# A change to a kernel

A Trainium2 kernel in raw Bass. Each change is traced through the code before it is run; then its result is given, and at the end why.

## The inputs

From the reference program:

~~~python
kernel_name = 'mk_vit_tower_cls_d1_tok_img1024_r4_c0a0ec'
~~~

The reference program's inputs, by name, type and shape:

~~~text
x: float32 [128, 3, 64, 64]
cls_tok: float32 [1, 1, 256]
L0_tok_W: float32 [256, 768]
L0_tok_b: float32 [256]
L0_tok_pos_emb: float32 [16, 256]
L0_attn_wq: float32 [256, 256]
L0_attn_wk_a: float32 [64, 256]
L0_attn_wk_b: float32 [256, 64]
L0_attn_wv_a: float32 [64, 256]
L0_attn_wv_b: float32 [256, 64]
L0_attn_wo: float32 [256, 256]
L0_ffn_Wq: float32 [256, 1024]
L0_ffn_bq: float32 [1024]
L0_ffn_Wk: float32 [256, 1024]
L0_ffn_bk: float32 [1024]
L0_ffn_Wv: float32 [256, 1024]
L0_ffn_bv: float32 [1024]
L0_ffn_Wr: float32 [256, 16]
L0_ffn_br: float32 [16]
L0_ffn_Wo: float32 [256, 256]
L0_ffn_bo: float32 [256]
~~~

## The kernel

This version passes the check below. Parts that the changes do not touch are left out, as marked.

~~~python
from contextlib import ExitStack
import concourse.bass as bass
from concourse import mybir
ALU = mybir.AluOpType
ACT = mybir.ActivationFunctionType
AX_X = mybir.AxisListType.X
F32 = mybir.dt.float32
F16 = mybir.dt.float16
I32 = mybir.dt.int32
P = 128
B = 128
D = 256
KT = D // P
NPATCH = 16
NTOK = NPATCH + 1
PDIM = 768
PKT = PDIM // P
NH1, HD1 = 16, 16
NE, HD2 = 16, 64
NSLOT = 4
EPS = 1e-5
BANK = 512
QROW = 32
IPG = P // QROW
NGRP = B // IPG
CHUNKS = [[0]] + [[4 * c + 1 + i for i in range(4)] for c in range(NPATCH // 4)]
UG = 2
UI = UG * IPG
NU = NGRP // UG
HH = NH1 // 2
ROWH = HH * NTOK
TP = IPG
NTILE = (B * NSLOT + NE * (TP - 1)) // TP
GR = 7
GU = 2 * GR
PU = GU * TP
NV = NTILE // GU
NPAIR = NTILE * TP
assert NV * GU == NTILE
TCOL = TP * NTOK
SLOTS = 3 * GR
HEAD_BITS = 4
PACKED = 4
WORDS = -(-GU // PACKED)
WHEAD = 2 * KT * 192
PITCH = NTOK * HD2
VCOL = HD2 + 2
XS, WS = 16.0, 64.0
QUADS = 2.0 ** 25
CONSTS = {}
_at = 0
CST_FIRST = 0
for _name, _n in (("ident", P), ("own_head", HH), ("even", 1), ("odd", 1), ("eps", 1), ("eps_scaled", 1), ("cos", D), ("sin", D),
                  ("before", P), ("one", P), ("tri", NE * NE), ("tile_starts", B // TP), ("pair", NPAIR),
# ... lines 55 to 57 left out
    if _name == "sin":
        CST_FIRST = _at
NCONST = _at
def free(ap, *dims):
    return bass.AP(ap.tensor, ap.offset, [tuple(ap.ap[0])] + [tuple(d) for d in dims])
def flat(ap):
    return ap.rearrange("p a b -> p (a b)")
def build(nc, a, out, pair_rows):
    with ExitStack() as ctx:
        wsplit = nc.dram_tensor("wsplit", (NE, P, WHEAD), F16, kind="Internal").ap()
        def sb(name, cols, dt=F32):
            return ctx.enter_context(nc.sbuf_tensor(name, [P, cols], dt))
        def sem(name):
            return ctx.enter_context(nc.semaphore(name))
        r1 = sb("r1", 2 * 2 * UI * ROWH + NGRP * D)
        xT = r1[:, 0:4 * PKT * 512].rearrange("p (c k n) -> p c k n", c=4, k=PKT)
        kx = r1[:, 0:4 * UI * ROWH].rearrange("p (u f n) -> p u f n", u=2, f=2)
        v1 = r1[:, 4 * UI * ROWH:].rearrange("p (g d) -> p g d", g=NGRP)
        _half = NTOK * D // 2
        xh = r1[:, 0:_half].bitcast(F16).rearrange("p (n d) -> p n d", n=NTOK)
        xl = r1[:, _half:2 * _half].bitcast(F16).rearrange("p (n d) -> p n d", n=NTOK)
        _bd = 2 * _half
        bd = r1[:, _bd:_bd + 2 * GU * TCOL].bitcast(F16).rearrange("p (u x g n) -> p u x g n", u=2, x=2, g=GU)
        _og = _bd + 2 * GU * TCOL
        og = r1[:, _og:_og + NSLOT * NTOK * HD2].rearrange("p (s n) -> p s n", s=NSLOT)
        og2 = r1[:, 0:NTOK * D].rearrange("p (n d) -> p n d", n=NTOK)
        wst = r1[:, 0:4 * 1536].rearrange("p (s n) -> p s n", s=4)
        r2 = sb("r2", 6144)
        tokw = r2[:, 0:PKT * D].rearrange("p (k d) -> p k d", k=PKT)
        xn = r2[:, 1536:1536 + 8 * D].rearrange("p (r d) -> p r d", r=8)
        xnT = r2[:, 3584:3584 + 2 * KT * 512].rearrange("p (u k n) -> p u k n", u=2, k=KT)
        latk = r2[:, 5632:6144]
        _o2 = 2 * GU * VCOL
        v2 = r2[:, 0:_o2].bitcast(F16).rearrange("p (u x g d) -> p u x g d", u=2, x=2, g=GU)
        o2 = r2[:, _o2:_o2 + 1792].rearrange("p (u g d) -> p u g d", u=2, g=GU)
# ... lines 93 to 151 left out
        shift = sb("shift", NTOK)
        xs = sb("xs", 2 * D)[:, :].rearrange("p (u d) -> p u d", u=2)
        mx = sb("mx", 2 * 32)[:, :].rearrange("p (u b) -> p u b", u=2)
        rs = sb("rs", 2 * 32)[:, :].rearrange("p (u b) -> p u b", u=2)
        rinv = sb("rinv", 2 * 32)[:, :].rearrange("p (u b) -> p u b", u=2)
        odd_part = sb("odd_part", 2 * 136)[:, :].rearrange("p (f n) -> p f n", f=2)
        msumT = sb("msumT", KT * P)[:, :].rearrange("p (k n) -> p k n", k=KT)
        rt = r2[:, 2048:3584]
        warm = sb("warm", 1)
        idx = sb("idx", NSLOT, I32)
        heads = sb("heads", WORDS * NV, I32)
        ps = ctx.enter_context(nc.psum_tensor("ps", [P, 8 * BANK], F32))
        def bank(i, lo=0, hi=BANK):
            return ps[:, i * BANK + lo:i * BANK + hi]
        def const(name):
            lo, hi = CONSTS[name]
            return cst[:, lo:hi]
        ident = const("ident")
        ld = {n: sem(f"ld_{n}") for n in
# ... lines 171 to 245 left out
        route = sem("route")
        mask_ready = sem("mask_ready")
        ranks_done = sem("ranks_done")
        compared = sem("compared")
        head_col = sem("head_col")
        head_row = sem("head_row")
        heads_ready = sem("heads_ready")
        pairs_ready = sem("pairs_ready")
        idx_ready = sem("idx_ready")
        hbo_ready = sem("hbo_ready")
        xg_clear = sem("xg_clear")
        fill_done = sem("fill_done")
        fill_act = sem("fill_act")
        fill_dve = sem("fill_dve")
        qk_done = sem("qk_done")
        q2_ready = sem("q2_ready")
        q2_low = sem("q2_low")
        k2_ready = sem("k2_ready")
        k2_low = sem("k2_low")
# ... lines 265 to 271 left out
        mx2_ready = sem("mx2_ready")
        sub2_done = sem("sub2_done")
        exp2_done = sem("exp2_done")
        rinv2_ready = sem("rinv2_ready")
        p2T_ready = sem("p2T_ready")
        pv2_done = sem("pv2_done")
        o2_ready = sem("o2_ready")
        o2_stored = [sem(f"o2_stored{i}") for i in range(2)]
        og_ready = [sem(f"og_ready{s}") for s in range(NSLOT)]
        og2_dve = sem("og2_dve")
        og2_act = sem("og2_act")
        og_turned = sem("og_turned")
        ogT_high = sem("ogT_high")
        ogT_ready = sem("ogT_ready")
        wo2_high = sem("wo2_high")
        wo2_split = sem("wo2_split")
        wo2_done = sem("wo2_done")
        y_ready = sem("y_ready")
        stored = sem("stored")
        def turned_pairs(c):
            return sum(-(-len(x) // 2) for x in CHUNKS[:c + 1])
        NPROJ = 4 * len(CHUNKS)
        HALF_PROJ = NPROJ // 2
        SPREAD = TCOL // 16 * 16
        def rows_of(v, first, rows, lo=0, n=GU):
            return bass.AP(pair_rows.tensor, (v * PU + IPG * lo) * PITCH + first * HD2,
                           [(HD2, rows), (IPG * PITCH, n), (1, HD2)])
        def stores(i):
            return 32 * (len(range(i, NV, 2)) + (i == (NV - 1) % 2))
        LATE = 5 * 16
        FIRST_PART = 3
        def slot_of(t):
            return t % SLOTS
        def part_of(t):
            at, i = divmod(t, GR)
            return at % 3 * 2 + (i >= FIRST_PART)
        def landed(t):
            at, i = divmod(t, GR)
            return 16 * (at // 3 + 1) * (GR - FIRST_PART if i >= FIRST_PART else FIRST_PART)
        def weigh_bank(v, r):
            return 4 if (v, r) == (NV - 1, 1) else 7
        def fill_bank(at):
            return at % 4 if at < NFILL else at % 2
        def turn_bank(k, i):
            return i % 2 if k else i
        def turned_heads(k, i, x):
            lo, n = P * BATCHES[i][0], P * len(BATCHES[i])
            return ogT1[:, i % 2, x, 0:n] if k else ogT0[:, x, lo:lo + n]
        BATCHES = [list(range(n, min(n + 4, NTOK))) for n in range(0, NTOK, 4)]
        WO_BANKS = 6
        OG_FIRST = 4
        NFILL = 8
        FILL_ACT = [0, 2, 4, 6, 7]
        FILL_DVE = [1, 3, 5]
        def fill_tokens(f):
            return (NTOK // 2 + 1) * (f % 2), NTOK // 2 + 1 - f % 2
        block = ctx.enter_context(nc.Block())
        @block.sync
        def _(sp):
            def load(name, dst, src):
                sp.dma_start(dst, src).then_inc(ld[name], 16)
            load("cls", h[:, 0, :], a["cls"].partition_broadcast(P))
            load("tokw", tokw, a["tokw"])
            def patches(i):
                load(f"x0_{i}", xT[:, 0, :, P * i:P * i + P], a["x"][0, :, :, P * i:P * i + P])
# ... lines 337 to 367 left out
            for s in range(4):
                sp.wait_ge(embedded, 4 if s < 2 else 8)
                load(f"w{s}", wst[:, s, :], a["w"][s])
            sp.wait_ge(w_low, 4)
# ... lines 372 to 374 left out
            def heads_of(v):
                _, words = nc.values_load_multi_w_load_instructions(
                    heads[0:1, WORDS * v:WORDS * v + WORDS], engines=(mybir.EngineType.SP,), min_val=0,
                    max_val=NE ** PACKED - 1,
                    skip_runtime_bounds_check_because="four heads of tiles, of four bits each")
                return words
            split_rows = wsplit.rearrange("e p n -> (e p n)")
            def weights_of(words, g):
                head = (words[g // PACKED] >> (HEAD_BITS * (g % PACKED))) % NE
                return split_rows[bass.ds(head * (P * WHEAD), P * WHEAD)].rearrange("(p n) -> p n", p=P)
            def weights_in(words, at):
                if at >= 3:
                    sp.wait_ge(v2_in, at - 2)
                for i in range(GR):
                    t = GR * at + i
                    sp.dma_start(ring[:, slot_of(t), :], weights_of(words, t % GU)).then_inc(head_in[part_of(t)], 16)
            def store_rows(v):
                sp.wait_ge(o2_ready, 2 * (v + 1))
                sp.dma_start(rows_of(v, 0, SPREAD), o2[0:SPREAD, v % 2]).then_inc(o2_stored[v % 2], 16)
                sp.dma_start(rows_of(v, SPREAD, TCOL - SPREAD), o2[SPREAD:TCOL, v % 2]).then_inc(o2_stored[v % 2], 16)
            for v in range(NV):
                words = heads_of(v)
# ... lines 397 to 407 left out
            STORES = ((0, 4), (4, 8), (8, 12), (12, 15), (15, 17))
# ... lines 409 to 413 left out
        def _(pool):
# ... lines 415 to 423 left out
            def bias(n):
                pool.tensor_tensor(h[:, n, :], h[:, n, :], tokb[:, :], ALU.add).then_inc(hb_ready, 1)
            def rotate(w, i):
                pool.tensor_tensor(w[:, 0, :], w[:, 0, :], const("cos"), ALU.mult).then_inc(turning, 1)
                pool.tensor_tensor(w[:, 1, :], w[:, 1, :], const("sin"), ALU.mult).then_inc(turning, 1)
                pool.wait_ge(turning, 2 * i + 2)
                pool.tensor_tensor(w[:, 0, :], w[:, 0, :], w[:, 1, :], ALU.add).then_inc(rotated, 1)
# ... lines 431 to 442 left out
            def expand(u):
                if u >= 2:
                    pool.wait_ge(s_done, u - 1)
                pool.tensor_tensor(
                    free(kx[:, u % 2, 0, :], (ROWH, UI), (NTOK, HH), (1, NTOK)),
                    free(kr[:, 0, UI * NTOK * u:], (NTOK, UI), (0, HH), (1, NTOK)),
                    free(const("own_head"), (0, UI), (1, HH), (0, NTOK)), ALU.mult).then_inc(kx0_ready, 1)
            def normalise(u):
                pool.wait_ge(rinv_ready, u + 1)
                pool.tensor_tensor(p1[:, u % 2, :, 0:NTOK], p1[:, u % 2, :, 0:NTOK],
                                   free(rinv[:, u % 2, :], (1, 32), (0, NTOK)), ALU.mult).then_inc(norm_done, 1)
# ... lines 454 to 463 left out
            def low_half(n):
                pool.wait_ge(xh_ready, n + 1)
                pool.tensor_tensor(xl[:, n, :], xs[:, n % 2, :], xh[:, n, :], ALU.subtract).then_inc(xl_ready, 1)
# ... lines 467 to 469 left out
            def clear_gaps(u):
                pool.memset(free(xg[:, u, 0, NTOK:], (QROW, 2 * KT * PU), (1, 1)), 0.0).then_inc(xg_clear, 1)
                pool.memset(free(xg32[:, u, NTOK // 2 + 1:], (QROW // 2, 2 * KT * PU), (1, QROW // 2 - NTOK // 2 - 1)),
                            0.0).then_inc(xg_clear, 1)
# ... lines 474 to 481 left out
            def add_bias(n):
                pool.tensor_tensor(h[:, n, :], h[:, n, :], bo[:, :], ALU.add).then_inc(hbo_ready, 1)
            def biased(v):
                return min(NTOK, max(0, 2 * (v - 1)))
# ... lines 486 to 504 left out
            def split_high(v):
                pool.wait_ge(k2_twice, min(2 * v + 3, 2 * NV))
                pool.wait_ge(p2T_ready, v + 1)
                if v >= 2:
                    pool.wait_ge(bd_ready, 4 * (v - 1))
                pool.tensor_copy(free(p2Tx[:, v % 2, 0], (QROW, GU), (1, NTOK)),
                                 free(p2T[:, v % 2], (QROW, GU), (1, NTOK))).then_inc(pT_high, 1)
            def split_low(v):
                if v == NV - 2:
                    pool.wait_ge(k2_twice, 2 * NV)
                pool.wait_ge(pT_high, v + 1)
                pool.tensor_tensor(free(p2Tx[:, v % 2, 1], (QROW, GU), (1, NTOK)),
                                   free(p2T[:, v % 2], (QROW, GU), (1, NTOK)),
                                   free(p2Tx[:, v % 2, 0], (QROW, GU), (1, NTOK)), ALU.subtract).then_inc(pT_low, 1)
            def block_diagonal(v, r, x):
                pool.wait_ge(pT_low if x else pT_high, v + 1)
                if v >= 2:
                    pool.wait_ge(pv2_done, 2 * (v - 2) + r + 1)
                pool.tensor_tensor(free(bd[:, v % 2, x, GR * r, :], (TCOL, GR), (NTOK, IPG), (1, NTOK)),
                                   free(p2Tx[:, v % 2, x, GR * r], (QROW, GR), (0, IPG), (1, NTOK)),
                                   free(quad[:, :], (0, GR), (1, IPG), (0, NTOK)), ALU.mult).then_inc(bd_ready, 1)
            pool.wait_ge(made, 2)
            keys_twice(0, 0)
# ... lines 528 to 540 left out
                for n in range(biased(v), biased(v + 1)):
                    add_bias(n)
                keys_twice(v + 1, 0)
            split_high(NV - 2)
            keys_twice(NV - 1, 1)
            split_low(NV - 2)
            for r in range(2):
                for x in range(2):
                    block_diagonal(NV - 2, r, x)
            split_high(NV - 1)
            split_low(NV - 1)
            for x in range(2):
                block_diagonal(NV - 1, 0, x)
            for n in range(biased(NV - 1), NTOK):
                add_bias(n)
            for i in range(2):
                pool.wait_ge(o2_stored[i], stores(i))
            pool.wait_ge(idx_ready, 1)
            for s in range(NSLOT):
                pool.indirect_dma_start(og[:, s, :], None, pair_rows,
                                        bass.IndirectOffsetOnAxis(ap=idx[:, s:s + 1], axis=0))\
                    .then_inc(og_ready[s], 16)
        @block.scalar
        def _(act):
            def turned(c, k):
                i = (turned_pairs(c - 1) if c else 0) + k
                act.wait_ge(xn_turned, i + 1)
                if c >= 2:
                    act.wait_ge(proj_in, 4 * (c - 2) + 2)
                    act.wait_ge(lat_in, c - 1)
                n = min(2, len(CHUNKS[c]) - 2 * k) * P
                nc.scalar.activation(free(xnT[:, c % 2, 0, 2 * P * k:], (512, KT), (1, n)),
                                     free(bank(2 + k), (256, KT), (1, n)), ACT.Copy).then_inc(xnT_ready, 1)
            def project_out(r):
                act.wait_ge(proj_in, r + 1)
                chunk = CHUNKS[r // 4]
                nc.scalar.activation(free((qr if r % 4 < 2 else kr)[:, r % 2, chunk[0]:], (1, len(chunk)), (NTOK, B)),
                                     free(bank(4 + r % 4), (P, len(chunk)), (1, P)), ACT.Copy).then_inc(proj_act, 1)
            act.wait_ge(ld["cst"], 16)
            act.wait_ge(lat_clear, 1)
            def deviation(n):
                act.wait_ge(mv_ready, n + 1)
                nc.scalar.activation(sd[:, n:n + 1], mv[:, n, 1:2], ACT.Sqrt, bias=const("eps")).then_inc(sd_ready, 1)
            def latents_out(c):
                chunk = CHUNKS[c]
                act.wait_ge(lat_in, c + 1)
                for g in range(UG):
                    nc.scalar.activation(
                        free(lat[:, chunk[0] + P * g:], (1, len(chunk)), (QROW * UI, NU), (QROW, IPG)),
                        free(bank(2, g), (P, len(chunk)), (UI, NU), (UG, IPG)), ACT.Copy).then_inc(lat_ready, 1)
            def split_high(s):
                act.wait_ge(ld[f"w{s}"], 16)
                nc.scalar.activation(wring[:, NE // 2 * (s % 2):NE // 2 * (s % 2 + 1), s // 2, 0, :],
                                     wst[:, s, :].rearrange("p (e d) -> p e d", e=NE // 2), ACT.Copy, scale=WS)\
                    .then_inc(w_high, 1)
# ... lines 596 to 617 left out
            act.wait_ge(ld["b"], 4 * 16)
            nc.scalar.activation(wb[:, :], braw[:, 0:P], ACT.Copy, scale=WS).then_inc(b_high, 1)
            project_out(4 * (len(CHUNKS) - 1) + 2)
            def v1_out(r):
                act.wait_ge(v_in, r + 1)
                nc.scalar.activation(free(v1[:, 2 * r, :], (1, BANK)), bank(4 + r % 4), ACT.Copy).then_inc(v_act, 1)
            def expand(u):
                if u >= 2:
                    act.wait_ge(s_done, u - 1)
                for e in range(HH):
                    lo = CONSTS["own_head"][0] + e
                    nc.scalar.activation(free(kx[:, u % 2, 1, e * NTOK:], (ROWH, UI), (1, NTOK)),
                                         free(kr[:, 1, UI * NTOK * u:], (NTOK, UI), (1, NTOK)), ACT.Copy,
                                         scale=cst[:, lo:lo + 1]).then_inc(kx1_ready, 1)
# ... lines 632 to 642 left out
            def odd_heads(u):
                act.wait_ge(pv_done, IPG * (u + 1))
                if u >= 1:
                    act.wait_ge(oT_ready, 2 * u)
                nc.scalar.activation(free(odd_part[:, 0, :], (136, 2), (NTOK, UI), (1, NTOK)),
                                     free(bank(4 + 2 * (u % 2), NTOK), (2 * NTOK, 2), (P, UI), (1, NTOK)),
                                     ACT.Copy, scale=const("odd")).then_inc(odd_ready, 1)
# ... lines 650 to 685 left out
            def fill_out(v, f):
                at = NFILL * v + f
                act.wait_ge(fill_done, at + 1)
                if v >= 2 and f == 0:
                    act.wait_ge(v2_in, 2 * (v - 1))
                    act.wait_ge(qk_done, 2 * (v - 1))
                first, n = fill_tokens(f)
                nc.scalar.activation(free(xg[:, v % 2, f // 2, first:], (QROW, PU), (1, n)),
                                     free(bank(fill_bank(at)), (1, PU), (PU, n)), ACT.Copy).then_inc(fill_act, 1)
            def q_out(v, r):
                act.wait_ge(qk_done, 2 * v + r + 1)
                if v < 2:
                    act.wait_ge(gap_clear, 1)
                else:
                    act.wait_ge(s2_done, 2 * (v - 2) + r + 1)
                    act.wait_ge(q2_low, 2 * (v - 2) + r + 1)
                nc.scalar.activation(free(q2[0:HD2, v % 2, GR * r, :], (P, GR), (QROW, IPG), (1, NTOK)),
                                     free(bank(2 + r)[0:HD2], (TCOL, GR), (NTOK, IPG), (1, NTOK)), ACT.Copy,
                                     scale=1 / (XS * WS)).then_inc(q2_ready, 1)
            def k_high(v, r):
                act.wait_ge(qk_done, 2 * v + r + 1)
                if v >= 2:
                    act.wait_ge(s2_done, 2 * (v - 2) + r + 1)
                    act.wait_ge(k2_twice, 2 * (v - 2) + r + 1)
                lo, n = GR * TCOL * r, GR * TCOL
                nc.scalar.activation(k2[HD2:P, v % 2, lo:lo + n], bank(2 + r, 0, n)[HD2:P], ACT.Copy,
                                     scale=1 / (XS * WS)).then_inc(k2_ready, 1)
            def v_out(v, r):
                act.wait_ge(v2_in, 2 * v + r + 1)
                if v >= 2:
                    act.wait_ge(pv2_done, 2 * (v - 2) + r + 1)
                    act.wait_ge(v2_low, 2 * (v - 2) + r + 1)
                nc.scalar.activation(v2[:, v % 2, 0, GR * r:GR * r + GR, 0:HD2], free(bank(4), (HD2, GR), (1, HD2)), ACT.Copy,
                                     scale=1 / (XS * WS)).then_inc(v2_ready, 1)
            def pick(v):
                act.wait_ge(s2_done, 2 * (v + 1))
                if v >= 2:
                    act.wait_ge(p2T_ready, v - 1)
                for j in range(IPG):
                    rows = slice(QROW * j, QROW * j + QROW)
                    nc.scalar.activation(free(p2[rows, v % 2, 0, :], (GR * QROW, 2), (QROW, GR), (1, NTOK)),
                                         free(bank(5, NTOK * j)[rows], (BANK, 2), (TCOL, GR), (1, NTOK)),
                                         ACT.Copy).then_inc(picked, 1)
            def exponent(v):
                act.wait_ge(sub2_done, v + 1)
                nc.scalar.activation(p2[:, v % 2, :, 0:NTOK], p2[:, v % 2, :, 0:NTOK], ACT.Exp,
                                     scale=HD2 ** -0.5).then_inc(exp2_done, 1)
            for f in FILL_ACT:
                fill_out(0, f)
            for v in range(NV - 1):
# ... lines 736 to 743 left out
                if v == 0:
                    act.wait_ge(slots_turned, 1)
                    nc.scalar.activation(slotsT, bank(7, 0, P)[0:HD2], ACT.Copy).then_inc(slotsT_ready, 1)
                v_out(v, 0)
                fill_out(v + 1, 4)
# ... lines 749 to 763 left out
            for x in range(2):
                act.wait_ge(pT_low if x else pT_high, NV)
                if x == 0:
                    act.wait_ge(pv2_done, 2 * (NV - 2))
                for i in range(IPG):
                    nc.scalar.activation(free(bd[:, (NV - 1) % 2, x, GR, NTOK * i:], (TCOL, GR), (1, NTOK)),
                                         free(p2Tx[:, (NV - 1) % 2, x, GR], (QROW, GR), (1, NTOK)), ACT.Copy,
                                         scale=quad[:, i:i + 1]).then_inc(bd_last, 1)
            act.wait_ge(ld["late"], LATE)
            nc.scalar.activation(free(wo2x[:, 0, 0, :], (1, KT * D)), free(wo2[:, 0, :], (1, KT * D)), ACT.Copy,
                                 scale=WS).then_inc(wo2_high, 1)
            for k in range(KT):
                s = 2 * k + 1
                act.wait_ge(og_ready[s], 16)
                for lo, hi in ((0, OG_FIRST), (OG_FIRST, NTOK)):
                    nc.scalar.activation(free(og2[:, lo, HD2 * s:], (D, hi - lo), (1, HD2)),
                                         free(og[:, s, HD2 * lo:], (HD2, hi - lo), (1, HD2)), ACT.Copy)\
                        .then_inc(og2_act, 1)
                for i, batch in enumerate(BATCHES):
                    e = len(BATCHES) * k + i
                    act.wait_ge(og_turned, e + 1)
                    if k == 1 and i >= 2:
                        act.wait_ge(wo2_done, BATCHES[i - 2][-1] + 1)
                    n = P * len(batch)
                    nc.scalar.activation(turned_heads(k, i, 0), bank(turn_bank(k, i), 0, n), ACT.Copy, scale=XS)\
                        .then_inc(ogT_high, 1)
        @block.vector
        def _(dve):
            dve.memset(ps[:, 0:4 * BANK], 0.0).then_inc(ps_clear, 1)
            def norm_stats(n):
                if n:
                    dve.wait_ge(embedded, n)
                    dve.wait_ge(hb_ready, n)
                    dve.tensor_tensor(h[:, n, :], bank((n - 1) % 2, 0, D), h[:, n, :], ALU.add).then_inc(h_ready, 1)
                    dve.wait_ge(h_ready, n)
                dve.bn_stats(stats[:, n, :], h[:, n, :]).then_inc(st_ready, 1)
                dve.wait_ge(st_ready, n + 1)
                dve.bn_aggr(mv[:, n, :], stats[:, n, :]).then_inc(mv_ready, 1)
            def norm_out(n):
                dve.wait_ge(sd_ready, n + 1)
                dve.reciprocal(rstd[:, n:n + 1], sd[:, n:n + 1]).then_inc(rstd_ready, 1)
                dve.wait_ge(rstd_ready, n + 1)
                if n >= 8:
                    c = (n - 8 + 3) // 4
                    dve.wait_ge(xn_turned, turned_pairs(c))
                dve.tensor_scalar(xn[:, n % 8, :], h[:, n, :], mv[:, n, 0:1], rstd[:, n:n + 1],
                                  ALU.subtract, ALU.mult).then_inc(xn_ready, 1)
            def project_out(r):
                dve.wait_ge(proj_in, r + 1)
                chunk = CHUNKS[r // 4]
                dve.tensor_copy(free((qr if r % 4 < 2 else kr)[:, r % 2, chunk[0]:], (1, len(chunk)), (NTOK, B)),
                                free(bank(4 + r % 4), (P, len(chunk)), (1, P))).then_inc(proj_dve, 1)
            def latents_out(c):
                dve.wait_ge(lat_ready, UG * (c + 1))
                if c >= 1:
                    dve.wait_ge(proj_in, 4 * c)
                chunk = CHUNKS[c]
                dve.tensor_copy(free(latk, (P, len(chunk)), (1, P)),
                                free(lat[:, chunk[0]:], (1, len(chunk)), (QROW, B))).then_inc(latk_ready, 1)
            def split_low(s):
                dve.wait_ge(w_high, s + 1)
                own = slice(NE // 2 * (s % 2), NE // 2 * (s % 2 + 1))
                dve.scalar_tensor_tensor(out=wring[:, own, s // 2, 1, :],
                                         in0=wst[:, s, :].rearrange("p (e d) -> p e d", e=NE // 2), scalar=WS,
                                         in1=wring[:, own, s // 2, 0, :], op0=ALU.mult, op1=ALU.subtract)\
                    .then_inc(w_low, 1)
# ... lines 830 to 854 left out
            dve.scalar_tensor_tensor(out=wb[low_rows, :], in0=braw[low_rows, 0:P], scalar=WS, in1=wb[low_rows, :],
                                     op0=ALU.mult, op1=ALU.subtract).then_inc(b_split, 1)
            def v_out(r):
                dve.wait_ge(v_in, r + 1)
                dve.tensor_copy(free(v1[:, 2 * r, :], (1, BANK)), bank(4 + r % 4)).then_inc(v_dve, 1)
# ... lines 860 to 862 left out
            def scores(u):
                return free(bank(2 * (u % 2)), (BANK, 2), (NTOK, 16), (1, NTOK))
            def soft_in(u):
                dve.wait_ge(s_done, u + 1)
                dve.tensor_reduce(mx[:, u % 2, :], scores(u), AX_X, ALU.max).then_inc(mx_ready, 1)
                dve.wait_ge(mx_ready, u + 1)
                if u >= 2:
                    dve.wait_ge(p1T_ready, u - 1)
                dve.tensor_tensor(free(p1[:, u % 2], (512, 2), (32, 16), (1, NTOK)), scores(u),
                                  free(mx[:, u % 2, :], (16, 2), (1, 16), (0, NTOK)),
                                  ALU.subtract).then_inc(sub_done, 1)
# ... lines 874 to 914 left out
            def residual(n):
                dve.wait_ge(wo1_done, n + 1)
                dve.tensor_tensor(h[:, n, :], bank(n % 4, 0, D), h[:, n, :], ALU.add).then_inc(h2_ready, 1)
            def moments(n):
                dve.wait_ge(h2_ready, n + 1)
                dve.bn_stats(stats[:, NTOK + n, :], h[:, n, :]).then_inc(st2_ready, 1)
            def spread(n):
                dve.wait_ge(st2_ready, n + 1)
                dve.bn_aggr(mv[:, NTOK + n, :], stats[:, NTOK + n, :]).then_inc(mv2_ready, 1)
            def scale(n):
                dve.wait_ge(sd2_ready, n + 1)
                dve.reciprocal(rstd[:, NTOK + n:NTOK + n + 1], sd[:, NTOK + n:NTOK + n + 1]).then_inc(rstd2_ready, 1)
            def shift_of(n):
                dve.wait_ge(rstd2_ready, n + 1)
                dve.scalar_tensor_tensor(out=shift[:, n:n + 1], in0=mv[:, NTOK + n, 0:1], scalar=-1.0,
                                         in1=rstd[:, NTOK + n:NTOK + n + 1], op0=ALU.mult, op1=ALU.mult)\
                    .then_inc(shift_ready, 1)
# ... lines 932 to 942 left out
            dve.wait_ge(made, 3)
            dve.tensor_reduce(sd[:, 0:1], head_part[:, :], AX_X, ALU.add).then_inc(made, 1)
            dve.wait_ge(made, 4)
            dve.wait_ge(bits_placed, PACKED + 2)
            dve.tensor_scalar(head16[:, :], bit_place[:, :], sd[:, 0:1], None, ALU.mult).then_inc(made, 1)
            steps = [0]
            def step(ins):
                steps[0] += 1
                ins.then_inc(route, 1)
                dve.wait_ge(route, steps[0])
# ... lines 953 to 972 left out
            fourth = top[:, NSLOT - 1:NSLOT]
            dve.tensor_scalar(over, dist, fourth, None, ALU.is_gt).then_inc(compared, 1)
            dve.tensor_scalar(level, dist, fourth, None, ALU.is_equal).then_inc(compared, 1)
            dve.wait_ge(compared, 1)
            step(dve.tensor_reduce(overs, over, AX_X, ALU.add))
            dve.wait_ge(compared, 2)
            step(dve.tensor_tensor_scan(taken, zeros[:, :], level, overs, ALU.add, ALU.add))
            step(dve.scalar_tensor_tensor(out=taken, in0=taken, scalar=float(NSLOT), in1=level,
                                          op0=ALU.is_le, op1=ALU.mult))
            dve.tensor_tensor(chosen, over, taken, ALU.add).then_inc(mask_ready, 1)
            dve.wait_ge(mask_ready, 1)
            step(dve.tensor_tensor_scan(taken, zeros[:, :], chosen, 0.0, ALU.add, ALU.add))
# ... lines 985 to 994 left out
            dve.scalar_tensor_tensor(out=tile_head[:, :], in0=tile_pair, scalar=span[:, 1:2],
                                     in1=sq2[:, 0:NTILE], op0=ALU.is_lt, op1=ALU.mult).then_inc(head_col, 1)
            dve.wait_ge(ranks_done, 2)
            step(dve.tensor_tensor(place, base, in_head, ALU.add))
            step(dve.tensor_tensor(place, place, chosen, ALU.mult))
            dve.wait_ge(head_row, 1)
            dve.tensor_copy(heads[0:1, :], bank(7, 64, 64 + WORDS * NV)[0:1]).then_inc(heads_ready, 1)
            by_slot = ((NE, NSLOT), (1, NE))
            step(dve.tensor_tensor(free(sl, *by_slot), free(slot, (0, NSLOT), (1, NE)),
                                   free(const("slot"), *by_slot), ALU.is_equal))
            step(dve.tensor_tensor(free(placed, *by_slot), free(sl, *by_slot), free(place, (0, NSLOT), (1, NE)),
                                   ALU.mult))
            step(dve.tensor_reduce(at_slot, free(placed, *by_slot), AX_X, ALU.add))
            dve.tensor_copy(idx[:, :], at_slot).then_inc(idx_ready, 1)
            def one_hot(lo, hi):
                for s in range(NSLOT):
                    if s == 0:
                        step(dve.tensor_scalar(hot[:, lo:hi], const("pair")[:, lo:hi], at_slot[:, 0:1], None,
                                               ALU.is_equal))
                    else:
                        last = s == NSLOT - 1
                        ins = dve.scalar_tensor_tensor(
                            out=pairs_of[:, lo:hi] if last else hot[:, lo:hi], in0=const("pair")[:, lo:hi],
                            scalar=at_slot[:, s:s + 1], in1=hot[:, lo:hi], op0=ALU.is_equal, op1=ALU.add)
                        if last:
                            ins.then_inc(pairs_ready, 1)
                        else:
                            step(ins)
            one_hot(0, 2 * PU)
            def fill_out(v, f):
                at = NFILL * v + f
                dve.wait_ge(fill_done, at + 1)
                if v >= 2 and f == 1:
                    dve.wait_ge(v2_in, 2 * (v - 1))
                    dve.wait_ge(qk_done, 2 * (v - 1))
                first, n = fill_tokens(f)
                dve.tensor_copy(free(xg[:, v % 2, f // 2, first:], (QROW, PU), (1, n)),
                                free(bank(fill_bank(at)), (1, PU), (PU, n))).then_inc(fill_dve, 1)
            def q_low(v, r):
                dve.wait_ge(q2_ready, 2 * v + r + 1)
                if v >= 2:
                    dve.wait_ge(s2_done, 2 * (v - 2) + r + 1)
                else:
                    dve.wait_ge(gap_clear, 2)
                rows = ((P, GR), (QROW, IPG), (1, NTOK))
                dve.scalar_tensor_tensor(
                    out=free(q2[HD2:P, v % 2, GR * r, :], *rows),
                    in0=free(bank(2 + r)[0:HD2], (TCOL, GR), (NTOK, IPG), (1, NTOK)), scalar=1 / (XS * WS),
                    in1=free(q2[0:HD2, v % 2, GR * r, :], *rows), op0=ALU.mult, op1=ALU.subtract).then_inc(q2_low, 1)
            def k_low(v, r):
                dve.wait_ge(k2_ready, 2 * v + r + 1)
                if v >= 2:
                    dve.wait_ge(s2_done, 2 * (v - 2) + r + 1)
                else:
                    dve.wait_ge(gap_clear, 2)
                lo, n = GR * TCOL * r, GR * TCOL
                dve.scalar_tensor_tensor(
                    out=k2l[0:HD2, v % 2, lo:lo + n], in0=bank(2 + r, 0, n)[HD2:P], scalar=1 / (XS * WS),
                    in1=k2[HD2:P, v % 2, lo:lo + n], op0=ALU.mult, op1=ALU.subtract).then_inc(k2_low, 1)
            def v_low(v, r):
                dve.wait_ge(v2_ready, 2 * v + r + 1)
                if v >= 2:
                    dve.wait_ge(pv2_done, 2 * (v - 2) + r + 1)
                dve.scalar_tensor_tensor(
                    out=v2[:, v % 2, 1, GR * r:GR * r + GR, 0:HD2], in0=free(bank(4), (HD2, GR), (1, HD2)),
                    scalar=1 / (XS * WS), in1=v2[:, v % 2, 0, GR * r:GR * r + GR, 0:HD2],
                    op0=ALU.mult, op1=ALU.subtract).then_inc(v2_low, 1)
            def soft_in(v):
                dve.wait_ge(picked, IPG * (v + 1))
                dve.tensor_reduce(mx[:, v % 2, 0:GU], p2[:, v % 2, :, 0:NTOK], AX_X, ALU.max).then_inc(mx2_ready, 1)
                dve.wait_ge(mx2_ready, v + 1)
                dve.tensor_tensor(p2[:, v % 2, :, 0:NTOK], p2[:, v % 2, :, 0:NTOK],
                                  free(mx[:, v % 2, :], (1, GU), (0, NTOK)), ALU.subtract).then_inc(sub2_done, 1)
            def turn(v):
                dve.wait_ge(exp2_done, v + 1)
                if v < 2:
                    dve.wait_ge(gap_clear, 3)
                if v >= 2:
                    dve.wait_ge(pT_low, v - 1)
                dve.transpose(free(p2T[:, v % 2], (1, GU * QROW)), free(p2[:, v % 2], (1, GU * QROW)))\
                    .then_inc(p2T_ready, 1)
            def head_out(v, r):
                at = 2 * v + r
                dve.wait_ge(pv2_done, at + 1)
                if v >= 2:
                    dve.wait_ge(o2_stored[v % 2], v // 2 * 32)
                dve.reciprocal(rinv[0:TCOL, r, 0:GR], free(bank(weigh_bank(v, r), HD2)[0:TCOL], (VCOL, GR)))\
                    .then_inc(rinv2_ready, 1)
                dve.wait_ge(rinv2_ready, at + 1)
                dve.tensor_tensor(o2[0:TCOL, v % 2, GR * r:GR * r + GR, :],
                                  free(bank(weigh_bank(v, r))[0:TCOL], (VCOL, GR), (1, HD2)),
                                  free(rinv[0:TCOL, r, :], (1, GR), (0, HD2)), ALU.mult).then_inc(o2_ready, 1)
            for f in FILL_DVE:
                fill_out(0, f)
            dve.tensor_tensor(free(sl, *by_slot), free(sl, *by_slot), free(chosen, (0, NSLOT), (1, NE)),
                              ALU.mult).then_inc(slots_ready, 1)
            for v in range(NV - 1):
                fill_out(v + 1, 1)
                if v == 0:
                    one_hot(2 * PU, NPAIR)
                if v >= 1:
                    soft_in(v - 1)
                fill_out(v + 1, 3)
                k_low(v, 0)
                if v >= 1:
                    turn(v - 1)
                if v == 1:
                    dve.wait_ge(bv_done, 1)
                    dve.wait_ge(ld["late"], LATE)
                    dve.tensor_tensor(bo[:, :], bank(7, 0, D), bo[:, :], ALU.add).then_inc(bo_ready, 1)
                fill_out(v + 1, 5)
                v_low(v, 0)
# ... lines 1107 to 1125 left out
            head_out(NV - 2, 0)
            v_low(NV - 1, 1)
            head_out(NV - 2, 1)
            head_out(NV - 1, 0)
            head_out(NV - 1, 1)
            dve.wait_ge(wo2_high, 1)
            dve.scalar_tensor_tensor(out=free(wo2x[:, 1, 0, :], (1, KT * D)), in0=free(wo2[:, 0, :], (1, KT * D)),
                                     scalar=WS, in1=free(wo2x[:, 0, 0, :], (1, KT * D)), op0=ALU.mult,
                                     op1=ALU.subtract).then_inc(wo2_split, 1)
            def lay_out(s):
                dve.wait_ge(og_ready[s], 16)
                for lo, hi in ((0, OG_FIRST), (OG_FIRST, NTOK)):
                    dve.tensor_copy(free(og2[:, lo, HD2 * s:], (D, hi - lo), (1, HD2)),
                                    free(og[:, s, HD2 * lo:], (HD2, hi - lo), (1, HD2))).then_inc(og2_dve, 1)
            def low_heads(k, i):
                e = len(BATCHES) * k + i
                dve.wait_ge(ogT_high, e + 1)
                dve.scalar_tensor_tensor(out=turned_heads(k, i, 1), in0=bank(turn_bank(k, i), 0, P * len(BATCHES[i])),
                                         scalar=XS, in1=turned_heads(k, i, 0), op0=ALU.mult, op1=ALU.subtract)\
                    .then_inc(ogT_ready, 1)
            lay_out(0)
            low_heads(0, 0)
            low_heads(0, 1)
            lay_out(2)
            for i in range(2, len(BATCHES)):
                low_heads(0, i)
            low_heads(1, 0)
            for i, batch in enumerate(BATCHES):
                if i + 1 < len(BATCHES):
                    low_heads(1, i + 1)
                for n in batch:
                    dve.wait_ge(wo2_done, n + 1)
                    dve.wait_ge(hbo_ready, n + 1)
                    dve.scalar_tensor_tensor(out=h[:, n, :], in0=bank(2 + n % WO_BANKS, 0, D), scalar=1 / (XS * WS),
                                             in1=h[:, n, :], op0=ALU.mult, op1=ALU.add).then_inc(y_ready, 1)
        @block.tensor
        def _(pe):
            def embed(n):
                c, i = divmod(n - 1, 4)
                pe.wait_ge(ld[f"x{c}" if c else f"x0_{i}"], 16)
                if n > 2:
                    pe.wait_ge(h_ready, n - 2)
                for k in range(PKT):
                    mm = pe.matmul(bank((n - 1) % 2, 0, D), xT[:, c, k, i * P:(i + 1) * P], tokw[:, k, :],
                                   start=k == 0, stop=k == PKT - 1)
                mm.then_inc(embedded, 1)
            def turn(c, k):
                pe.wait_ge(xn_ready, CHUNKS[c][min(2 * k + 1, len(CHUNKS[c]) - 1)] + 1)
                if c >= 1 and k == 0:
                    pe.wait_ge(lat_ready, UG * c)
                if c >= 2 and k == 1:
                    pe.wait_ge(xnT_ready, turned_pairs(c - 1))
                for i, n in enumerate(CHUNKS[c][2 * k:2 * k + 2]):
                    for t in range(KT):
                        mm = pe.transpose(bank(2 + k, 256 * t + P * i, 256 * t + P * i + P),
                                          xn[:, n % 8, P * t:P * t + P], ident)
                mm.then_inc(xn_turned, 1)
            def project(r, moving, weights, kts):
                if r >= 4:
                    pe.wait_ge(proj_dve if r % 2 else proj_act, (r - 4) // 2 + 1)
                n = P * len(CHUNKS[r // 4])
                for k in range(kts):
                    mm = pe.matmul(bank(4 + r % 4, 0, n), weights(k)[:, P * (r % 2):P * (r % 2) + P], moving(k),
                                   start=k == 0, stop=k == kts - 1)
                mm.then_inc(proj_in, 1)
# ... lines 1191 to 1203 left out
            def keys(c):
                if c == 0:
                    pe.wait_ge(rotated, 3)
                pe.wait_ge(latk_ready, c + 1)
                latents = lambda k: latk[:, 0:P * len(CHUNKS[c])]
                project(4 * c + 2, latents, lambda k: wk[:, 0, :], 1)
                project(4 * c + 3, latents, lambda k: wk[:, 0, :], 1)
            def keep_awake(times):
                for i in range(times):
                    pe.matmul(bank(3), ident16[:, :], free(ident16[:, :], (0, 4), (1, P)), start=True, stop=True)
# ... lines 1214 to 1287 left out
            def sum_tokens(n):
                pe.wait_ge(xl_ready, n + 1)
                for k in range(KT):
                    for x in (xh, xl):
                        mm = pe.matmul(bank(4 + k, 0, P), x[:, n, P * k:P * k + P], ident16[:, :],
                                       start=n == 0 and x is xh, stop=n == NTOK - 1 and x is xl)
                return mm
            SUM_LAG = 5
# ... lines 1296 to 1346 left out
            def gathered(v):
                pe.wait_ge(fill_act, len(FILL_ACT) * (v + 1))
                pe.wait_ge(fill_dve, len(FILL_DVE) * (v + 1))
            TERMS = [(k, w, x) for k in range(KT) for w, x in ((0, 0), (1, 0), (0, 1))]
# ... lines 1351 to 1418 left out
            for v in range(NV - 1):
# ... lines 1420 to 1425 left out
                if v == 0:
                    pe.wait_ge(slots_ready, 1)
                    pe.transpose(bank(7, 0, P)[0:HD2], rt[:, 768:832], ident).then_inc(slots_turned, 1)
                if v == 1:
                    pe.wait_ge(bv_out_ready, 1)
# ... lines 1431 to 1455 left out
            weigh2(NV - 2, 0)
            v_of(NV - 1, 1)
            weigh2(NV - 2, 1)
            keep_awake(9)
            weigh2(NV - 1, 0)
            weigh2(NV - 1, 1)
            pe.wait_ge(ld["late"], LATE)
            def turn_heads(k, i):
                e = len(BATCHES) * k + i
                pe.wait_ge(og2_dve, 2 * (k + 1) - (i == 0))
                pe.wait_ge(og2_act, 2 * (k + 1) - (i == 0))
                if k == 1:
                    pe.wait_ge(ogT_ready, i + 1 if i < 2 else e - 1)
                for at, n in enumerate(BATCHES[i]):
                    mm = pe.transpose(bank(turn_bank(k, i), P * at, P * at + P), og2[:, n, P * k:P * k + P], ident)
                mm.then_inc(og_turned, 1)
            for i in range(2):
                pe.wait_ge(o2_stored[i], stores(i))
            keep_awake(24)
            pe.wait_ge(wo2_split, 1)
            for i in range(len(BATCHES)):
                turn_heads(0, i)
            turn_heads(1, 0)
            for i, batch in enumerate(BATCHES):
                if i + 1 < len(BATCHES):
                    turn_heads(1, i + 1)
                pe.wait_ge(ogT_ready, len(BATCHES) + i + 1)
                for at, n in enumerate(batch):
                    if n >= WO_BANKS:
# ... lines 1485 to 1493 left out
    def put(name, value):
        lo, hi = CONSTS[name]
        tab[:, lo:hi] = value
# ... lines 1497 to 1516 left out
def kernel(**inputs):
# ... lines 1518 to 1522 left out
    def tiled(w):
        return np.ascontiguousarray(w.reshape(-1, P, w.shape[1]).transpose(1, 0, 2))
    rows = np.concatenate([np.arange(D), np.arange(D) ^ 1])
# ... lines 1526 to 1554 left out
    aps = {n: nc.dram_tensor(f"in_{n}", v.shape, mb.dt.from_np(v.dtype), kind="ExternalInput").ap()
           for n, v in arrays.items()}
    out = nc.dram_tensor("out", (B, NTOK, D), F32, kind="ExternalOutput").ap()
    pair_rows = nc.dram_tensor("pair_rows", (NPAIR, NTOK * HD2), F32, kind="Internal").ap()
# ... lines 1559 to 1562 left out
~~~

## The check

Each version is built for the chip and then run in the instruction-level simulator with its race detector on. The run must end, and the outputs must be finite and agree with the reference within bounds. A version can fail by a data race, a semaphore race, a deadlock, NaN or inf, wrong values, a read of memory that it has not written, or a refusal by the build. The simulator fills memory that was never written with NaN and refuses most reads of bytes that still belong to an earlier tile. The race detector takes semaphore waits and drains, with what follows from them, as order. Queue order serves between TensorE's matmuls and transposes, except in the row-tile case below; on another engine it does not order a compute instruction's write after an earlier compute instruction's read, whatever the distance. It also counts as data races, when nothing orders them, two engines on one PSUM bank and 32-partition quadrant, reads included; two matmuls from different row tiles of one tiling mode into one bank and quadrant; and two Pool instructions in which different Q7 cores both read or both write the same 16 partitions, the cores being counted from each operand's start partition. A wait on an engine's compute instruction covers its earlier compute instructions. Most reads of SBUF or PSUM bytes last written under another tensor's name are refused, padding included.

## Change 1, to the kernel above

~~~diff
--- before.py
+++ after.py
@@ -80,7 +80,6 @@
         bd = r1[:, _bd:_bd + 2 * GU * TCOL].bitcast(F16).rearrange("p (u x g n) -> p u x g n", u=2, x=2, g=GU)
         _og = _bd + 2 * GU * TCOL
         og = r1[:, _og:_og + NSLOT * NTOK * HD2].rearrange("p (s n) -> p s n", s=NSLOT)
-        og2 = r1[:, 0:NTOK * D].rearrange("p (n d) -> p n d", n=NTOK)
         wst = r1[:, 0:4 * 1536].rearrange("p (s n) -> p s n", s=4)
         r2 = sb("r2", 6144)
         tokw = r2[:, 0:PKT * D].rearrange("p (k d) -> p k d", k=PKT)
@@ -158,7 +157,8 @@
         msumT = sb("msumT", KT * P)[:, :].rearrange("p (k n) -> p k n", k=KT)
         rt = r2[:, 2048:3584]
         warm = sb("warm", 1)
-        idx = sb("idx", NSLOT, I32)
+        idx = sb("idx", 2 * NSLOT, I32)
+        aside = sb("aside", 2 * NSLOT)
         heads = sb("heads", WORDS * NV, I32)
         ps = ctx.enter_context(nc.psum_tensor("ps", [P, 8 * BANK], F32))
         def bank(i, lo=0, hi=BANK):
@@ -252,6 +252,7 @@
         heads_ready = sem("heads_ready")
         pairs_ready = sem("pairs_ready")
         idx_ready = sem("idx_ready")
+        set_aside = sem("set_aside")
         hbo_ready = sem("hbo_ready")
         xg_clear = sem("xg_clear")
         fill_done = sem("fill_done")
@@ -278,8 +279,6 @@
         o2_ready = sem("o2_ready")
         o2_stored = [sem(f"o2_stored{i}") for i in range(2)]
         og_ready = [sem(f"og_ready{s}") for s in range(NSLOT)]
-        og2_dve = sem("og2_dve")
-        og2_act = sem("og2_act")
         og_turned = sem("og_turned")
         ogT_high = sem("ogT_high")
         ogT_ready = sem("ogT_ready")
@@ -319,7 +318,9 @@
             return ogT1[:, i % 2, x, 0:n] if k else ogT0[:, x, lo:lo + n]
         BATCHES = [list(range(n, min(n + 4, NTOK))) for n in range(0, NTOK, 4)]
         WO_BANKS = 6
-        OG_FIRST = 4
+        GATHERED = 32
+        EARLY = {0: NV - 3, 1: NV - 3, 2: NV - 2, 3: NV - 2}
+        NOWHERE = 4096
         NFILL = 8
         FILL_ACT = [0, 2, 4, 6, 7]
         FILL_DVE = [1, 3, 5]
@@ -547,19 +548,30 @@
             for r in range(2):
                 for x in range(2):
                     block_diagonal(NV - 2, r, x)
+            pool.wait_ge(idx_ready, 2)
+            def gather_rows(s, late):
+                pool.indirect_dma_start(og[:, s, :], None, pair_rows,
+                                        bass.IndirectOffsetOnAxis(ap=idx[:, NSLOT * late + s:NSLOT * late + s + 1], axis=0),
+                                        bounds_check=NPAIR - 1, oob_is_err=False).then_inc(og_ready[s], 16)
+            for s in (0, 1):
+                for i in range(2):
+                    pool.wait_ge(o2_stored[i], 32 * len(range(i, EARLY[s], 2)))
+                gather_rows(s, 0)
             split_high(NV - 1)
             split_low(NV - 1)
             for x in range(2):
                 block_diagonal(NV - 1, 0, x)
+            for s in (2, 3):
+                for i in range(2):
+                    pool.wait_ge(o2_stored[i], 32 * len(range(i, EARLY[s], 2)))
+                gather_rows(s, 0)
             for n in range(biased(NV - 1), NTOK):
                 add_bias(n)
             for i in range(2):
                 pool.wait_ge(o2_stored[i], stores(i))
-            pool.wait_ge(idx_ready, 1)
             for s in range(NSLOT):
-                pool.indirect_dma_start(og[:, s, :], None, pair_rows,
-                                        bass.IndirectOffsetOnAxis(ap=idx[:, s:s + 1], axis=0))\
-                    .then_inc(og_ready[s], 16)
+                pool.wait_ge(og_ready[s], 16)
+                gather_rows(s, 1)
         @block.scalar
         def _(act):
             def turned(c, k):
@@ -773,12 +785,6 @@
             nc.scalar.activation(free(wo2x[:, 0, 0, :], (1, KT * D)), free(wo2[:, 0, :], (1, KT * D)), ACT.Copy,
                                  scale=WS).then_inc(wo2_high, 1)
             for k in range(KT):
-                s = 2 * k + 1
-                act.wait_ge(og_ready[s], 16)
-                for lo, hi in ((0, OG_FIRST), (OG_FIRST, NTOK)):
-                    nc.scalar.activation(free(og2[:, lo, HD2 * s:], (D, hi - lo), (1, HD2)),
-                                         free(og[:, s, HD2 * lo:], (HD2, hi - lo), (1, HD2)), ACT.Copy)\
-                        .then_inc(og2_act, 1)
                 for i, batch in enumerate(BATCHES):
                     e = len(BATCHES) * k + i
                     act.wait_ge(og_turned, e + 1)
@@ -1005,7 +1011,6 @@
             step(dve.tensor_tensor(free(placed, *by_slot), free(sl, *by_slot), free(place, (0, NSLOT), (1, NE)),
                                    ALU.mult))
             step(dve.tensor_reduce(at_slot, free(placed, *by_slot), AX_X, ALU.add))
-            dve.tensor_copy(idx[:, :], at_slot).then_inc(idx_ready, 1)
             def one_hot(lo, hi):
                 for s in range(NSLOT):
                     if s == 0:
@@ -1092,6 +1097,15 @@
                 fill_out(v + 1, 1)
                 if v == 0:
                     one_hot(2 * PU, NPAIR)
+                    for s in range(NSLOT):
+                        for late, outside in ((0, ALU.is_ge), (1, ALU.is_lt)):
+                            dve.tensor_scalar(aside[:, NSLOT * late + s:NSLOT * late + s + 1], at_slot[:, s:s + 1],
+                                              float(PU * EARLY[s]), float(NOWHERE), outside, ALU.mult)\
+                                .then_inc(set_aside, 1)
+                    dve.wait_ge(set_aside, 2 * NSLOT)
+                    for late in range(2):
+                        dve.tensor_tensor(idx[:, NSLOT * late:NSLOT * late + NSLOT], at_slot,
+                                          aside[:, NSLOT * late:NSLOT * late + NSLOT], ALU.add).then_inc(idx_ready, 1)
                 if v >= 1:
                     soft_in(v - 1)
                 fill_out(v + 1, 3)
@@ -1132,22 +1146,13 @@
             dve.scalar_tensor_tensor(out=free(wo2x[:, 1, 0, :], (1, KT * D)), in0=free(wo2[:, 0, :], (1, KT * D)),
                                      scalar=WS, in1=free(wo2x[:, 0, 0, :], (1, KT * D)), op0=ALU.mult,
                                      op1=ALU.subtract).then_inc(wo2_split, 1)
-            def lay_out(s):
-                dve.wait_ge(og_ready[s], 16)
-                for lo, hi in ((0, OG_FIRST), (OG_FIRST, NTOK)):
-                    dve.tensor_copy(free(og2[:, lo, HD2 * s:], (D, hi - lo), (1, HD2)),
-                                    free(og[:, s, HD2 * lo:], (HD2, hi - lo), (1, HD2))).then_inc(og2_dve, 1)
             def low_heads(k, i):
                 e = len(BATCHES) * k + i
                 dve.wait_ge(ogT_high, e + 1)
                 dve.scalar_tensor_tensor(out=turned_heads(k, i, 1), in0=bank(turn_bank(k, i), 0, P * len(BATCHES[i])),
                                          scalar=XS, in1=turned_heads(k, i, 0), op0=ALU.mult, op1=ALU.subtract)\
                     .then_inc(ogT_ready, 1)
-            lay_out(0)
-            low_heads(0, 0)
-            low_heads(0, 1)
-            lay_out(2)
-            for i in range(2, len(BATCHES)):
+            for i in range(len(BATCHES)):
                 low_heads(0, i)
             low_heads(1, 0)
             for i, batch in enumerate(BATCHES):
@@ -1462,12 +1467,12 @@
             pe.wait_ge(ld["late"], LATE)
             def turn_heads(k, i):
                 e = len(BATCHES) * k + i
-                pe.wait_ge(og2_dve, 2 * (k + 1) - (i == 0))
-                pe.wait_ge(og2_act, 2 * (k + 1) - (i == 0))
+                pe.wait_ge(og_ready[2 * k], GATHERED)
+                pe.wait_ge(og_ready[2 * k + 1], GATHERED)
                 if k == 1:
                     pe.wait_ge(ogT_ready, i + 1 if i < 2 else e - 1)
                 for at, n in enumerate(BATCHES[i]):
-                    mm = pe.transpose(bank(turn_bank(k, i), P * at, P * at + P), og2[:, n, P * k:P * k + P], ident)
+                    mm = pe.transpose(bank(turn_bank(k, i), P * at, P * at + P), free(og[:, 2 * k, HD2 * n:], (NTOK * HD2, 2), (1, HD2)), ident)
                 mm.then_inc(og_turned, 1)
             for i in range(2):
                 pe.wait_ge(o2_stored[i], stores(i))
~~~

### Trace

**Step 1. Hunks, in order.**
- `og2` view (`r1` columns 0..4351) removed.
- `idx` grows from 4 to 8 int32 columns; `aside` is new, 8 fp32 columns.
- Semaphore `set_aside` added; `og2_dve` and `og2_act` removed.
- `OG_FIRST` replaced by `GATHERED = 32`, `EARLY` and `NOWHERE = 4096`.
- Pool: four early gathers into `og`, then four late ones, all bounds-checked, 16 each on `og_ready[s]`.
- ACT: copies from `og` to `og2` for slots 1 and 3 removed.
- DVE: the old `idx` copy goes; eight `tensor_scalar` and two adds appear at `v == 0`; `lay_out` goes.
- PE: `turn_heads` waits on `og_ready` and transposes straight from `og` with a (1088, 2), (1, 64) pattern.

**Step 2. Sizes.** NTILE = (512 + 48) / 4 = 140, GU = 14, PU = 56, NV = 10, NPAIR = 560, TCOL = 68. `_bd` = 4352 and `_og` = 4352 + 1904 = 6256. `og` ends at 10608, inside `r1`'s 4352 + 8192 = 12544 columns. The new names add 48 bytes per partition; the total cannot be formed from the printed lines.

**Step 3. Index arithmetic.** Thresholds are 56·7 = 392 for slots 0 and 1, and 56·8 = 448 for slots 2 and 3. For late = 0, `(at_slot is_ge thr) * 4096` is added, so 391 stays 391 and 392 becomes 4488. For late = 1, `is_lt` turns 391 into 4487 and leaves 392. With `bounds_check=NPAIR - 1` = 559, each partition is in range in exactly one of the two gathers, so together they fill every partition of `og[:, s, :]`. All values are exact in fp32 and `idx` is int32 as before.

**Step 4. DVE hazards of the new block.** Is `aside` read before it lands? Eight increments and `dve.wait_ge(set_aside, 2 * NSLOT)` close that. `at_slot` was finished under `step(...)`, and `one_hot(2 * PU, NPAIR)` reads it at the same place, so it is still live. Its storage may lie in `rt` (`r2` 2048..3583), which `o2` (1848..3639) overlays. The adds that read it are followed by `soft_in(0)` at v = 1, whose `dve.wait_ge(mx2_ready, v + 1)` covers earlier DVE instructions. `head_out(0, r)` also needs `pv2_done`, which depends on that softmax, so the overwrite is ordered. Pool waits `idx_ready` 2, meaning both adds.

**Step 5. Are rows below the threshold stored before the early gather?** `rows_of` places v at rows 56v to 56v+55. For EARLY = 7 the waits are 32·4 = 128 on `o2_stored[0]` (v = 0, 2, 4, 6) and 32·3 = 96 on `o2_stored[1]` (v = 1, 3, 5). For EARLY = 8 both are 128. Could a later store supply part of a count? The store of v = 8 needs `head_out(8)`, which waits `o2_stored[0]` for 8//2·32 = 128; v = 7 waits for 96 on the other; v = 9 waits for 128. Only the intended increments can meet each wait. The late gathers wait 160 and 192 through `stores(i)`.

**Step 6. Stores of v = 7, 8 and 9 beside an early gather.** These may still be in flight while the gather reads `pair_rows`. The rows differ: the early gather for slots 0 and 1 takes only rows below 392, while v = 7 starts at 392; slots 2 and 3 stop below 448, where v = 8 starts. Skipped indices touch nothing. By bytes there is no overlap. A detector that took the whole `pair_rows` operand as read would see one; the Trainium skill does not say how the simulator counts this, so it remains a risk.

**Step 7. The two gathers into `og`.** `pool.wait_ge(og_ready[s], 16)` precedes `gather_rows(s, 1)`. The Trainium skill's DMA page says the full count is what shows that the data has landed, and that two transfers on one semaphore can mix their increments. Here the second starts only after 16, so 32 means both. PE waits `GATHERED` on both slots of the pair.

**Step 8. Early overwrite of `r1`.** Printed aliases of 6256..10607 are `xT` and `v1`, both from the first layer, finished long before Pool reaches `block_diagonal(NV - 2, ...)` with its `pv2_done` wait. `bd` ends exactly at 6256 and `wst` at 6144. Aliases in the left-out allocation lines are not visible.

**Step 9. Deadlock.** Pool blocks before `split_high(9)` until v = 0..6 are stored. Before that, `block_diagonal(8, 1, x)` already waited `pv2_done` 2·6 + 2 = 14, so tile group 6 is weighed and only `head_out(6)` and the SP store remain. Could DVE stand before `head_out(6)` on Pool work from group 9? `turn(9)` asks only `pT_low` 8, given by `split_low(7)`; `keys_twice(NV - 1, 1)` is already issued. Slots 2 and 3 need `head_out(7)`, whose `bd` is done; `head_out(8)` and `head_out(9)` are printed later. Group 9's Pool block precedes that second wait. ACT's `bd_last` part needs only `pT_high` and `pT_low`, issued by then. No cycle appears, though the DVE order in the left-out lines is unseen.

**Step 10. Waits lost with the removed copies.** PE's waits on `og2_dve` and `og2_act` also covered earlier DVE and ACT work. Now `pe.wait_ge(wo2_split, 1)` covers DVE through the split, and the split waits `wo2_high`, covering ACT up to there. Bank 4, read by `head_out(9, 1)`, is rewritten by `turn_heads(0, 4)` after that wait. ACT writes `turned_heads` only after `og_turned`; DVE waits `ogT_high`. The k = 1 turns into banks 0 and 1 wait `ogT_ready` 1 and 2, then 6 and up, with counts unchanged: `low_heads` still runs e = 0..4, then 5. The first output matmul goes to bank 2 after `ogT_ready` 6, after e = 2 was read.

**Step 11. New transpose operand.** `free(og[:, 2 * k, HD2 * n:], (1088, 2), (1, 64))` gives 128 columns: slot 2k's token n, then slot 2k+1's, the order `og2` had at column P·k. At n = 16, k = 1 the last element is 3·1088 + 1024 + 63 = 4351, within 4352. The Trainium skill's SBUF page lets later dimensions be element steps within a partition, so two free dimensions are encodable. Whether the builder's transpose insists on a two-dimensional input against the [128, 128] output is not printed.

**Step 12. Weighing.** No printed line yields a certain fault. The riskiest access is the early gather of `pair_rows` beside later stores; `PU * EARLY[s]` together with the `o2_stored` thresholds keeps its rows disjoint and landed. Next come the shape of the transpose operand and a hidden alias of `og`. The forecast is a pass, with a data race as the main alternative.

Verdict before the run: it passes the check (chance of passing: 68 in 100).

### Result

The version was refused by the build.

~~~text
AssertionError: matmul: the stationary operand (lhsT) lowers to [[12544, 128], [1088, 2], [1, 64]], which must be a [K, M] pattern with exactly one free dimension (got 3 dims including the partition dim); slice or rearrange lhsT so its free dims merge (the compiler back end: "RHS AP can only have one free dimension")
  line 1564, in kernel: build(nc, aps, out, pair_rows)
  line 1166, in build: @block.tensor
  line 1482, in _: turn_heads(0, i)
  line 1475, in turn_heads: mm = pe.transpose(bank(turn_bank(k, i), P * at, P * at + P), free(og[:, 2 * k, HD2 * n:], (NTOK * HD2, 2), (1, HD2)), ident)
~~~

## Trying a fix

The message refuses the data operand of `pe.transpose` in `turn_heads`, because `transpose` passes it as the stationary operand, which may have one free dimension only. Change 1 replaced a contiguous 128-column slice of `og2` by `free(og[:, 2 * k, HD2 * n:], (NTOK * HD2, 2), (1, HD2))`. It lowers to 128 partitions of row step 12544, then [1088, 2] and [1, 64]; 64 is not 1088, so the two runs cannot merge. Step 11 left this rule open. A repair needs one free dimension per stationary operand without restoring `og2`. Two transposes per token supply that: slot 2k into output partitions 0..63, slot 2k+1 into 64..127. Interleaving `og` instead would give the gather a strided destination that no printed line tries. No other printed stationary operand that the change touches has this form.

~~~diff
--- before.py
+++ after.py
@@ -1473,5 +1473,7 @@
                     pe.wait_ge(ogT_ready, i + 1 if i < 2 else e - 1)
                 for at, n in enumerate(BATCHES[i]):
-                    mm = pe.transpose(bank(turn_bank(k, i), P * at, P * at + P), free(og[:, 2 * k, HD2 * n:], (NTOK * HD2, 2), (1, HD2)), ident)
+                    for j in range(2):
+                        mm = pe.transpose(bank(turn_bank(k, i), P * at, P * at + P)[HD2 * j:HD2 * j + HD2],
+                                          og[:, 2 * k + j, HD2 * n:HD2 * n + HD2], ident)
                 mm.then_inc(og_turned, 1)
             for i in range(2):
~~~

Each stationary operand is now 64 adjacent columns, as in the printed transpose of `rt[:, 768:832]`. The halves fill the same 128 partitions in the old order, use all 128 rows, and keep one increment per batch on the last transpose. New is an output starting at partition 64, a legal column tile if the builder derives it. Hidden until now are the early gathers: a race with later stores of `pair_rows`, or an unseen alias of `og`. A pass is somewhat likelier than not. Chance of passing: 62 in 100.

The patched version was refused by the build.

~~~text
DOES NOT COMPILE: (Matmult: I-9394)Source Kernel "kernel:"File "kernel.py",line 1476 [INTERNAL_ERROR] [NCC_IBIR151] PSUM partition on transpose matrix multiplication outputs must be 0, got partition 64 instead!
[cut]
~~~

### A second try, on top of the first

The first fault is gone: the one-free-dimension assertion no longer fires. The first try's diagnosis held, but its patch fell short, since it gave the second half a place that a transpose may not have. NCC_IBIR151 at line 1476, the added `pe.transpose`, says that a transpose's PSUM output must start at partition 0 and got 64; the rest of the message is cut. For `j == 1` the slice `[HD2 * j:HD2 * j + HD2]` starts at 64. Slot 2k+1 still has to land in partitions 64..127. The refusal names transpose outputs only. The Trainium skill's TensorE page gives `lhsT.T @ rhs` for a plain matmul and allows an output at partition 64. A matmul against `ident` therefore turns the same 64 columns.

~~~diff
--- before.py
+++ after.py
@@ -1474,6 +1474,6 @@
                 for at, n in enumerate(BATCHES[i]):
                     for j in range(2):
-                        mm = pe.transpose(bank(turn_bank(k, i), P * at, P * at + P)[HD2 * j:HD2 * j + HD2],
-                                          og[:, 2 * k + j, HD2 * n:HD2 * n + HD2], ident)
+                        mm = pe.matmul(bank(turn_bank(k, i), P * at, P * at + P)[HD2 * j:HD2 * j + HD2],
+                                       og[:, 2 * k + j, HD2 * n:HD2 * n + HD2], ident, start=True, stop=True)
                 mm.then_inc(og_turned, 1)
             for i in range(2):
~~~

The plain matmul falls outside the refused class, and each is a complete group over its own columns and quadrants, so clearing bits loses no sum. Products with 0 and 1 keep finite values. All matmuls use 128 contraction rows, hence one row tile; the increment still follows the last one. Open risks are another backend limit on the partition-64 output, the race detector's reading of the early gathers beside stores of `pair_rows`, and an unseen alias of `og`. A pass is likelier than not. Chance of passing: 66 in 100.

The patched version passed the check.

The run confirms that a plain matmul against `ident` builds with its output at partition 64, and no race or alias of `og` was reported; the patched version was not run on a chip. It cures the fault for the check and keeps the change, giving up each transpose in `turn_heads`, one per token and `k`, for two matmuls. The first forecast's "a legal column tile" holds for this float32 matmul output; a transpose output must start at partition 0.

## Why change 1 failed

The builder lowers the data of a transpose as the stationary operand, and that operand must have exactly one free dimension; the rule comes from the first message. Before the change, `og2` held each token's D columns side by side, so every slice of P columns was a single run.

The second message gives another rule: a transpose's PSUM output must start at partition 0. The call before the change wrote all 128 partitions from 0 and met it. The plain float32 matmul of the patch is not held to it.

On a chip. The build refuses this version, so no program exists and nothing reaches a chip.

The trace in hindsight. Step 11 went wrong. It worked out the operand's extent correctly (last element 4351), but then let the general SBUF rule, "two free dimensions are encodable", stand for an operand of TensorE. It never asked which role the data plays: the tensor-engine page of the Trainium skill says a transpose is a matmul with the data as one operand, and the stationary side is loaded separately. It left the shape question as "not printed", and step 12 ranked it second. Step 9 also leaves out a wait, though not one behind this failure: ACT's `bd_last` part needs `pv2_done` at `2 * (NV - 2)` besides `pT_high` and `pT_low`.

The printed code gave a warning. Visible stationary operands such as `x[:, n, P * k:P * k + P]` and `xn[:, n % 8, P * t:P * t + P]` are single runs. The two-dimensional `free(ident16[:, :], (0, 4), (1, P))` in `keep_awake` is a moving operand.

The risks in steps 6 and 8, later stores of `pair_rows` beside an early gather and a hidden alias of `og`, could not show while the build stopped first. The patched version ran with the early gathers in place, and the check reported neither.

To carry over. When a change removes a layout copy and feeds a strided view straight to a matmul or transpose, find which operand is stationary (for `pe.transpose`, the data) and check that its free dimensions merge into one. When splitting a transpose to get there, check also that each output starts at partition 0, or use a plain float32 matmul against the identity.
